# A change to a kernel

A Trainium2 kernel in raw Bass. Each change is traced through the code before it is run; then its result is given, and at the end why.

## The inputs

The reference program's inputs, by name, type and shape:

~~~text
x: float32 [64, 256, 256]
adj: float32 [256, 256]
L0_gnn_W1: float32 [256, 512]
L0_gnn_W2: float32 [512, 1024]
L0_gnn_W3: float32 [1024, 256]
L1_gnn_W1: float32 [256, 128]
L1_gnn_b1: float32 [128]
L1_gnn_W2: float32 [128, 256]
L1_gnn_b2: float32 [256]
~~~

## The kernel

This version passes the check below. Parts that the changes do not touch are left out, as marked.

~~~python
from contextlib import ExitStack
import concourse.bass as bass
from concourse import mybir
F32 = mybir.dt.float32
ALU = mybir.AluOpType
ACT = mybir.ActivationFunctionType
AX = mybir.AxisListType
P = 128
N = 256
NB = N // P
LAST = N - 2
C0 = 16
KS = 20
ROUNDS = 2
REFINE = 2
UNROLL = 15
LN_EPS = 1e-5
HOUSE = 12
TURN = 4 * UNROLL + 4
STURM0 = TURN * ((N - 1) // UNROLL) + 5
STURM = STURM0 + 4
VTURN = 3 * UNROLL + 4
S_UNITS = 8
CONSTS = 14
SLOTS2 = 8
STEPS = 18
LEVELS = 4
NEAR = 1e-12
DEFLATE = 0.45 * 8 * 2.0 ** -24 / 2 ** 0.5
def gnn_spectral_kernel(nc, x, adj, g_w1, g_w2, g_w3, s_w1, s_b1, s_w2, s_b2, out):
    B = x.shape[0]
    F = x.shape[2]
    H1 = g_w1.shape[1]
    H2 = g_w2.shape[1]
    HS = s_w1.shape[1]
    FB, H1B, H2B = F // P, H1 // P, H2 // P
    xrows = x.rearrange("n (b p) f -> n p b f", p=P)
    outrows = out.rearrange("n (b p) f -> n p b f", p=P)
    x1_dram = nc.dram_tensor("x1_dram", (B, N, F), F32, kind="Internal").ap()
    x1rows = x1_dram.rearrange("n (b p) f -> n p b f", p=P)
    with ExitStack() as ctx:
        def sb(name, shape):
            return ctx.enter_context(nc.sbuf_tensor(name, shape, F32))
        def pb(name, shape):
            return ctx.enter_context(nc.psum_tensor(name, shape, F32))
        def sem(name):
            return ctx.enter_context(nc.semaphore(name))
        ones = sb("ones", [P, P])
        ident = sb("ident", [P, NB, N])
        below = sb("below", [P, NB, N])
        cut = sb("cut", [P, KS])
        cut0 = sb("cut0", [P, C0])
        points0 = sb("points0", [P, C0])
        cnt0 = sb("cnt0", [P, C0])
        found0 = sb("found0", [P, NB, 4])
        index = sb("index", [P, NB])
        w1 = sb("w1", [P, FB, H1])
        w2 = sb("w2", [P, H1B, H2])
        w3 = sb("w3", [P, H2B, F])
        v1 = sb("v1", [P, FB, HS])
        v2 = sb("v2", [P, F])
        c1 = sb("c1", [P, 1])
        c2 = sb("c2", [P, F])
        mhalf = sb("mhalf", [P, NB])
        coef = sb("coef", [P, 4, NB])
        tiny = sb("tiny", [P, 1])
        pad = sb("pad", [P, N])
        guard = sb("guard", [P, 2 * NB])
        adj_sb = sb("adj_sb", [P, NB, N])
        adjT = sb("adjT", [P, NB, N])
        weightT = sb("weightT", [P, NB, N])
        A = sb("A", [P, NB, N])
        tmp = sb("tmp", [P, NB, N])
        QT = sb("QT", [P, NB, N])
        prod = sb("prod", [P, NB, N])
        small = sb("small", [P, 16, NB])
        xe = sb("xe", [P, NB, 2])
        u = sb("u", [P, NB])
        un = sb("un", [P, NB])
        pn = sb("pn", [P, NB])
        w = sb("w", [P, NB])
        sc = sb("sc", [P, 12])
        Eb = sb("Eb", [P, N])
        Db = sb("Db", [P, N])
        ne2 = sb("ne2", [P, N])
        Eabs = sb("Eabs", [P, N])
        points = sb("points", [P, NB, KS])
        piv = sb("piv", [P, UNROLL + 1, NB * KS])
        negs = sb("negs", [P, UNROLL, NB * KS])
        nec = sb("nec", [P, UNROLL])
        pinv = sb("pinv", [P, NB * KS])
        cnt = sb("cnt", [P, NB * KS])
        below_j = sb("below_j", [P, NB, KS])
        found = sb("found", [P, NB])
        lo = sb("lo", [P, NB])
        step = sb("step", [P, 1])
        lam = sb("lam", [P, NB])
        ext = sb("ext", [P, 8])
        Y = sb("Y", [P, N, NB])
        qc = sb("qc", [P, UNROLL + 1, 2 * NB])
        rc = sb("rc", [P, UNROLL, 2 * NB])
        nefc = sb("nefc", [P, UNROLL, 2 * NB])
        NEfb = sb("NEfb", [P, N, 2 * NB])
        Qfb = sb("Qfb", [P, N, 2 * NB])
        Rfb = sb("Rfb", [P, N, 2 * NB])
        gam = sb("gam", [P, N, NB])
        gmin = sb("gmin", [P, NB])
        hot = sb("hot", [P, NB, N])
        mul_up = sb("mul_up", [P, NB, N])
        mul_dn = sb("mul_dn", [P, NB, N])
        up = sb("up", [P, NB, N])
        dn = sb("dn", [P, NB, N])
        Z = sb("Z", [P, NB, N])
        Zsq = sb("Zsq", [P, NB, N])
        nrm = sb("nrm", [P, 6, NB])
        lev = sb("lev", [P, 6, NB, 16])
        sgn = sb("sgn", [P, 4, NB])
        thr = sb("thr", [P, 2])
        T = sb("T", [P, NB, N])
        R = sb("R", [P, NB, N])
        E = sb("E", [P, NB, N])
        delta = sb("delta", [P, NB, N])
        winv = sb("winv", [P, NB, N])
        lamrow = sb("lamrow", [P, N])
        Zt = sb("Zt", [P, NB, N])
        U = sb("U", [P, NB, N])
        UT = sb("UT", [P, NB, N])
        xl = sb("xl", [P, 2, NB, F])
        xr = sb("xr", [P, 2, NB, F])
        xin = sb("xin", [P, SLOTS2, NB, F])
        h = sb("h", [P, 2, NB, F])
        h2 = sb("h2", [P, 4, NB, F])
        stat = sb("stat", [P, 2, 6, NB])
        aggT = sb("aggT", [P, 2, FB, N])
        hid = sb("hid", [P, 2, NB, H1])
        agg2T = sb("agg2T", [P, 2, H1B, N])
        hid2T = sb("hid2T", [P, 2, H2B, N])
        g3 = sb("g3", [P, 2, NB, F])
        res = sb("res", [P, 2, NB, F])
        bn = sb("bn", [P, 2, NB, 6])
        mv = sb("mv", [P, 2, NB, 2])
        rs = sb("rs", [P, 2, 4, NB])
        specT = sb("specT", [P, 2, FB, N])
        sh = sb("sh", [P, 2, N])
        so = sb("so", [P, 2, NB, F])
        ps = [pb(f"ps{i}", [P, 512]) for i in range(8)]
        p_sc, p_p, p_u, p_g = ps[0], ps[1], ps[2], ps[3]
        ring = ps[4:8]
        p2 = [ps[0:4], ps[4:8]]
        load_adj, load_w = sem("load_adj"), sem("load_w")
        load_xl = [sem(f"load_xl{i}") for i in range(2)]
        load_xr = [sem(f"load_xr{i}") for i in range(2)]
        load_x1 = [sem(f"load_x1_{i}") for i in range(SLOTS2)]
        consts, transposed, deg_ready, deg_root = sem("consts"), sem("transposed"), sem("deg_ready"), sem("deg_root")
        dis_ready, dis_rows, qt_init, setup_v = sem("dis_ready"), sem("dis_rows"), sem("qt_init"), sem("setup_v")
        col_ready, dots, root, house_v = sem("col_ready"), sem("dots"), sem("root"), sem("house_v")
        u_ready, pcol, prow, urow = sem("u_ready"), sem("pcol"), sem("prow"), sem("urow")
        pn_ready, kappa, grow, qprod, qt_done = sem("pn_ready"), sem("kappa"), sem("grow"), sem("qprod"), sem("qt_done")
        un_ready = sem("un_ready")
        diag_ready, diag_rows, tri_v, sturm_v, vec_v = sem("diag_ready"), sem("diag_rows"), sem("tri_v"), sem("sturm_v"), sem("vec_v")
        lam_ready, lam_top, z_root_in, z_root = sem("lam_ready"), sem("lam_top"), sem("z_root_in"), sem("z_root")
        z_ready, z_turned, zt_ready, u_made, u_saved, ut_saved = (
            sem("z_ready"), sem("z_turned"), sem("zt_ready"), sem("u_made"), sem("u_saved"), sem("ut_saved"))
        ln_sum, ln_mean, ln_sq, ln_p, h_ready = sem("ln_sum"), sem("ln_mean"), sem("ln_sq"), sem("ln_p"), sem("h_ready")
        cnt_ready, cnt_rows = sem("cnt_ready"), sem("cnt_rows")
        gram, tz_ready, e_ready, ze_ready = sem("gram"), sem("tz_ready"), sem("e_ready"), sem("ze_ready")
        w_ready, ln2_p, s_evac = sem("w_ready"), sem("ln2_p"), sem("s_evac")
        unit, evac, x1_ready, x1_saved = sem("unit"), sem("evac"), sem("x1_ready"), sem("x1_saved")
        ln2_v, h2_ready = sem("ln2_v"), sem("h2_ready")
        s_unit, s_agg, s_hid, s_out, fin_ready, stored = (
            sem("s_unit"), sem("s_agg"), sem("s_hid"), sem("s_out"), sem("fin_ready"), sem("stored"))
        LN_AT = (3, 10)
        FROM_ONE = (qprod, house_v, sturm_v, vec_v, evac, x1_ready, s_unit, s_out, fin_ready)
        primer = sb("primer", [P, len(FROM_ONE)])
        block = ctx.enter_context(nc.Block())
        def blocks(k0):
            return range(1 if k0 + 1 >= P else 0, NB)
        WITH_STEPS = LAST // STEPS
        GROUPS = [(0, 3), (3, 6), (6, 8), (8, 11), (11, WITH_STEPS)]
        TAIL = range(STEPS * WITH_STEPS, LAST)
        PAIRS = B // 2
        REFINE_AT, REFINE_EVERY, TURN_AT, VECTORS_AT = 14, 4, 56, 60
        FIRST_ROUND = WITH_STEPS + 4
        UNITS = [(s, j, q) for s, parts in
                 (("agg", 1), ("hid", NB), ("agg2", H1B // 2), ("hid2", H2B // 2), ("g3", 1), ("res", 1))
                 for j in range(2) for q in range(parts)]
        NU = len(UNITS)
        AT = {n: i for i, n in enumerate(UNITS)}
        SIZE = {"agg": 4, "hid": 4, "agg2": 4, "hid2": 8, "g3": 16, "res": 4}
        PARTS = {"agg": 1, "hid": 1, "agg2": 1, "hid2": 2, "g3": 4, "res": 1}
        FRAGS = [(i, p, PARTS[st]) for i, (st, _, _) in enumerate(UNITS) for p in range(PARTS[st])]
        SLOTS = (4, 1, 3)
        WORK = [(i, m, SIZE[st] // (2 if st == "hid" else SIZE[st])) for i, (st, _, _) in enumerate(UNITS)
                for m in range(2 if st == "hid" else SIZE[st])]
        BESIDE = [[[] for _ in SLOTS] for _ in range(STEPS)]
# ... lines 196 to 203 left out
        def completed(slot):
            return [i for i, m in slot if m == (2 if UNITS[i][0] == "hid" else SIZE[UNITS[i][0]]) - 1]
        @block.sync
        def _(sp):
# ... lines 208 to 213 left out
            def load(dst, sems, pair):
                for j in range(2):
                    sp.dma_start(dst[:, j, :, :], xrows[bass.ds(2 * pair + j, 1), :, :, :]
                                 .rearrange("o p b f -> p (o b) f")).then_inc(sems[j], 16)
            def save_pair(pair):
                sp.wait_ge(x1_ready, 2 * pair + 3)
                for j in range(2):
                    sp.dma_start(x1rows[bass.ds(2 * pair + j, 1), :, :, :].rearrange("o p b f -> p (o b) f"),
                                 xr[:, j, :, :]).then_inc(x1_saved, 16)
                sp.wait_ge(x1_saved, 32 * pair + 32)
# ... lines 224 to 234 left out
            def load_one(b, slot):
                sp.dma_start(xin[:, slot, :, :], x1rows[bass.ds(b, 1), :, :, :]
                             .rearrange("o p b f -> p (o b) f")).then_inc(load_x1[slot], 16)
            def store_one(b, slot):
                sp.wait_ge(fin_ready, b + 2)
                sp.dma_start(outrows[bass.ds(b, 1), :, :, :].rearrange("o p b f -> p (o b) f"),
                             xin[:, slot, :, :]).then_inc(stored, 16)
                sp.wait_ge(stored, 16 * b + 16)
# ... lines 243 to 252 left out
        def _(pool):
            pool.memset(ones[:, :], 1.0).then_inc(consts, 1)
            pool.memset(below[:, :, :], 1.0).then_inc(consts, 1)
            pool.memset(ident[:, :, :], 0.0).then_inc(consts, 1)
            pool.memset(mhalf[:, :], -0.5).then_inc(consts, 1)
# ... lines 258 to 263 left out
            pool.affine_select(out=ident[:, :, :], in_=ident[:, :, :], compare_op=ALU.not_equal, fill=1.0, base=0,
                               pattern=[[P, NB], [-1, N]], channel_multiplier=1).then_inc(consts, 1)
            pool.affine_select(out=below[:, :, :], in_=below[:, :, :], compare_op=ALU.is_gt, fill=0.0, base=0,
                               pattern=[[P, NB], [-1, N]], channel_multiplier=1).then_inc(consts, 1)
            pool.iota(cut[:, :], pattern=[[1, KS]], base=1, channel_multiplier=0,
# ... lines 269 to 273 left out
            pool.wait_ge(consts, CONSTS)
            pool.tensor_copy(QT[:, :, :], ident[:, :, :]).then_inc(qt_done, 1)
            def add_product(k, b0):
                pool.wait_ge(qprod, k + 2)
                pool.wait_ge(qt_done, k + 1)
                pool.tensor_tensor(QT[:, b0:NB, :], QT[:, b0:NB, :], prod[:, b0:NB, :], ALU.add).then_inc(qt_done, 1)
            def ln_minus_mean(pair, j):
                st = stat[:, j, :, :]
                n = 2 * pair + j
                pool.wait_ge(ln_sum, n + 1)
                pool.tensor_tensor(st[:, 1, :], st[:, 0, :], coef[:, 0, :], ALU.mult).then_inc(ln_mean, 1)
            def ln_scale(pair, j):
                st = stat[:, j, :, :]
                n = 2 * pair + j
                pool.wait_ge(ln_sq, n + 1)
                pool.tensor_tensor(st[:, 3, :], st[:, 2, :], coef[:, 1, :], ALU.mult).then_inc(ln_p, 1)
                pool.wait_ge(ln_p, 4 * n + 1)
                pool.tensor_tensor(st[:, 3, :], st[:, 3, :], coef[:, 2, :], ALU.add).then_inc(ln_p, 1)
                pool.wait_ge(ln_p, 4 * n + 2)
                pool.tensor_tensor(st[:, 4, :], st[:, 3, :], mhalf[:, :], ALU.pow).then_inc(ln_p, 1)
                pool.wait_ge(ln_p, 4 * n + 3)
                pool.tensor_tensor(st[:, 5, :], st[:, 1, :], st[:, 4, :], ALU.mult).then_inc(ln_p, 1)
            def add_x(pair, j):
                pool.wait_ge(load_xr[j], 16 * pair + 16)
                pool.wait_ge(evac, NU * pair + AT["res", j, 0] + 2)
                pool.tensor_tensor(xr[:, j, :, :], xr[:, j, :, :], res[:, j, :, :], ALU.add).then_inc(x1_ready, 1)
# ... lines 300 to 322 left out
            def ln2_scalars(pair, s):
                b = 2 * pair + s
                pool.wait_ge(ln2_v, 4 * NB * pair + 4 * NB)
                pool.tensor_tensor(rs[:, s, 0, :], mv[:, s, :, 1], coef[:, 2, :], ALU.add).then_inc(ln2_p, 1)
                pool.wait_ge(ln2_p, 4 * b + 1)
                pool.tensor_tensor(rs[:, s, 1, :], rs[:, s, 0, :], mhalf[:, :], ALU.pow).then_inc(ln2_p, 1)
                pool.wait_ge(ln2_p, 4 * b + 2)
                pool.tensor_tensor(rs[:, s, 2, :], mv[:, s, :, 0], rs[:, s, 1, :], ALU.mult).then_inc(ln2_p, 1)
                pool.wait_ge(ln2_p, 4 * b + 3)
                pool.tensor_tensor(rs[:, s, 3, :], rs[:, s, 2, :], coef[:, 3, :], ALU.mult).then_inc(ln2_p, 1)
# ... lines 333 to 336 left out
        def _(act):
            act.wait_ge(deg_ready, 1)
            act.activation(small[:, 3, :], small[:, 2, :], ACT.Sqrt).then_inc(deg_root, 1)
            def step_root(k):
                act.wait_ge(dots, k + 1)
                act.activation(sc[:, 0:1], p_sc[:, 0:1], ACT.Sqrt, bias=tiny[:, 0:1]).then_inc(root, 1)
            def step_product(k, bl):
                act.wait_ge(grow, k + 1)
                act.wait_ge(un_ready, k + 1)
                act.wait_ge(qt_done, k + 1)
                for b in bl:
                    ins = act.activation(prod[:, b, :], p_g[:, 0:N], ACT.Copy, scale=un[:, b:b + 1])
                ins.then_inc(qprod, 1)
            def ln_sums(pair, j):
                act.wait_ge(load_xl[j], 16 * pair + 16)
                for b in range(NB):
                    ins = act.activation(h[:, j, b, :], xl[:, j, b, :], ACT.Copy, accum_out=stat[:, j, 0, b:b + 1])
                ins.then_inc(ln_sum, 1)
            def ln_squares(pair, j):
                act.wait_ge(ln_mean, 2 * pair + j + 1)
                for b in range(NB):
                    ins = act.activation(h[:, j, b, :], xl[:, j, b, :], ACT.Square,
                                         bias=stat[:, j, 1, b:b + 1], accum_out=stat[:, j, 2, b:b + 1])
                ins.then_inc(ln_sq, 1)
            def ln_apply(pair, j):
                act.wait_ge(ln_p, 4 * (2 * pair + j) + 4)
                for b in range(NB):
                    ins = act.activation(h[:, j, b, :], xl[:, j, b, :], ACT.Relu,
                                         bias=stat[:, j, 5, b:b + 1], scale=stat[:, j, 4, b:b + 1])
                ins.then_inc(h_ready, 1)
            LN = (ln_sums, ln_squares, ln_apply)
            def evacuate(pair, i):
                stage, j, q = UNITS[i]
                dst = {"agg": lambda: aggT[:, j, :, :], "hid": lambda: hid[:, j, q:q + 1, :],
                       "agg2": lambda: agg2T[:, j, 2 * q:2 * q + 2, :],
                       "hid2": lambda: hid2T[:, j, 2 * q:2 * q + 2, :],
                       "g3": lambda: g3[:, j, :, :], "res": lambda: res[:, j, :, :]}[stage]()
                act.wait_ge(unit, NU * pair + i + 1)
                if stage == "res":
                    act.wait_ge(x1_ready, 2 * pair + j + 1)
                act.activation(dst.rearrange("p a n -> p (a n)"), ring[i % 4][:, :],
                               ACT.Relu if stage in ("hid", "hid2") else ACT.Copy).then_inc(evac, 1)
# ... lines 379 to 381 left out
            for first, last in GROUPS:
                with act.Fori(first, last) as t:
                    for s in range(STEPS):
                        k = STEPS * t + s
                        step_root(k)
                        for i in completed(BESIDE[s - 1][2]) if s else []:
                            evacuate(t, i)
                        for j, at in enumerate(LN_AT):
                            if 0 <= s - at < 6 and (s - at) % 2 == 0:
                                LN[(s - at) // 2](t + 1, j)
                        for i in completed(BESIDE[s][0]) + completed(BESIDE[s][1]):
                            evacuate(t, i)
# ... lines 394 to 399 left out
            def pair_body(pair, more):
                for i in range(NU):
                    evacuate(pair, i)
                    for j in range(2):
                        if more and AT["hid2", j, 0] <= i < AT["hid2", j, 0] + len(LN):
                            LN[i - AT["hid2", j, 0]](pair + 1, j)
# ... lines 406 to 411 left out
            def normalise(pair, slot):
                for j in range(2):
                    act.wait_ge(ln2_p, 4 * (2 * pair + j) + 4)
                    for r in range(NB):
                        ins = act.activation(h2[:, (slot + j) % 4, r, :], xin[:, slot + j, r, :], ACT.Relu,
                                             bias=rs[:, j, 3, r:r + 1], scale=rs[:, j, 1, r:r + 1])
                    ins.then_inc(h2_ready, 1)
            def second(pair, q, more):
                for j in range(2):
                    act.wait_ge(s_unit, S_UNITS * pair + 2 + j)
                    act.activation(specT[:, j, :, :].rearrange("p a n -> p (a n)"), p2[j][0][:, :],
                                   ACT.Copy).then_inc(s_evac, 1)
                for j in range(2):
                    act.wait_ge(s_unit, S_UNITS * pair + 4 + j)
                    act.activation(sh[:, j, :], p2[j][1][:, 0:N], ACT.Relu, bias=c1[:, 0:1]).then_inc(s_evac, 1)
                if more:
                    normalise(pair + 1, 2 * ((q + 1) % (SLOTS2 // 2)))
# ... lines 429 to 435 left out
        def _(dve):
            count = [0]
            def link(ins):
                count[0] += 1
                ins.then_inc(setup_v, 1)
                dve.wait_ge(setup_v, count[0])
            def flat(t):
                return t[:, :, :].rearrange("p b n -> p (b n)")
            link(dve.memset(tiny[:, :], 1e-30))
            dve.memset(xe[:, :, :], 0.0).then_inc(setup_v, 1)
            dve.memset(u[:, :], 0.0).then_inc(setup_v, 1)
            dve.memset(un[:, :], 0.0).then_inc(setup_v, 1)
            count[0] += 3
            dve.wait_ge(transposed, 1)
            dve.wait_ge(load_adj, 16)
            dve.wait_ge(consts, CONSTS)
            link(dve.tensor_copy(adjT[:, :, :].rearrange("p b n -> p (b n)"), ps[7][:, :]))
            dve.tensor_tensor(weightT[:, :, :], adjT[:, :, :], adjT[:, :, :], ALU.mult).then_inc(w_ready, 1)
            link(dve.tensor_tensor(A[:, :, :], adj_sb[:, :, :], ident[:, :, :], ALU.mult))
            link(dve.tensor_reduce(small[:, 0, :], A[:, :, :], AX.X, ALU.add))
            link(dve.tensor_tensor(tmp[:, :, :], adjT[:, :, :], adj_sb[:, :, :], ALU.add))
            link(dve.tensor_reduce(small[:, 1, :], tmp[:, :, :], AX.X, ALU.add))
            link(dve.tensor_tensor(small[:, 1, :], small[:, 1, :], small[:, 0, :], ALU.subtract))
            dve.tensor_scalar(small[:, 2, :], small[:, 1, :], 1e-30, None, ALU.max).then_inc(deg_ready, 1)
            dve.wait_ge(deg_root, 1)
            link(dve.reciprocal(small[:, 4, :], small[:, 3, :]))
            link(dve.tensor_tensor(small[:, 5, :], small[:, 4, :], small[:, 4, :], ALU.mult))
            link(dve.tensor_tensor(small[:, 5, :], small[:, 5, :], small[:, 2, :], ALU.mult))
            link(dve.tensor_scalar(small[:, 5, :], small[:, 5, :], -0.5, 1.5, ALU.mult, ALU.add))
            link(dve.tensor_tensor(small[:, 4, :], small[:, 4, :], small[:, 5, :], ALU.mult))
            link(dve.tensor_scalar(small[:, 6, :], small[:, 1, :], 0.0, None, ALU.is_gt))
            dve.tensor_tensor(small[:, 7, :], small[:, 4, :], small[:, 6, :], ALU.mult).then_inc(dis_ready, 1)
            dve.wait_ge(dis_ready, 1)
            link(dve.tensor_scalar(small[:, 8, :], small[:, 7, :], -0.5, None, ALU.mult))
            link(dve.tensor_tensor(small[:, 9, :], small[:, 7, :], small[:, 1, :], ALU.mult))
            link(dve.tensor_tensor(small[:, 9, :], small[:, 9, :], small[:, 7, :], ALU.mult))
            link(dve.tensor_scalar(small[:, 9, :], small[:, 9, :], -1.0, None, ALU.add))
            dve.wait_ge(dis_rows, 1)
            for b in range(NB):
                link(dve.scalar_tensor_tensor(tmp[:, b, :], tmp[:, b, :], small[:, 8, b:b + 1], p_p[:, 0:N],
                                              ALU.mult, ALU.mult))
                link(dve.scalar_tensor_tensor(A[:, b, :], ident[:, b, :], small[:, 9, b:b + 1], tmp[:, b, :],
                                              ALU.mult, ALU.add))
            link(dve.tensor_copy(xe[:, :, 1], ident[:, :, 1]))
            def householder(k, k0, bl):
                b0 = bl[0]
                def done(i):
                    dve.wait_ge(house_v, HOUSE * k + i + 1)
                def at(ins):
                    ins.then_inc(house_v, 1)
                dve.wait_ge(house_v, HOUSE * k + 1)
                dve.tensor_tensor(xe[:, b0:NB, 0], A[:, b0:NB, bass.ds(k, 1)].squeeze(2),
                                  below[:, b0:NB, bass.ds(k, 1)].squeeze(2), ALU.mult).then_inc(col_ready, 1)
                dve.wait_ge(root, k + 1)
                at(dve.reciprocal(sc[:, 2:3], sc[:, 0:1]))
                at(dve.tensor_scalar(sc[:, 1:2], p_sc[:, 1:2], 0.0, 0.5, ALU.is_lt, ALU.subtract))
                done(1)
                at(dve.scalar_tensor_tensor(sc[:, 3:4], p_sc[:, 0:1], sc[:, 2:3], sc[:, 0:1], ALU.mult, ALU.add))
                done(3)
                at(dve.tensor_tensor(sc[:, 4:5], sc[:, 3:4], sc[:, 1:2], ALU.mult))
                done(4)
                dve.scalar_tensor_tensor(u[:, b0:NB], xe[:, b0:NB, 1], sc[:, 4:5], xe[:, b0:NB, 0],
                                         ALU.mult, ALU.subtract).then_inc(u_ready, 1)
                at(dve.tensor_scalar(sc[:, 5:6], p_sc[:, 1:2], sc[:, 4:5], sc[:, 4:5], ALU.subtract, ALU.mult))
                done(5)
                at(dve.reciprocal(sc[:, 6:7], sc[:, 5:6]))
                done(6)
                dve.wait_ge(pcol, k + 1)
                dve.tensor_scalar(pn[:, b0:NB], p_u[:, N + b0:N + NB], sc[:, 6:7], None,
                                  ALU.mult).then_inc(pn_ready, 1)
                dve.wait_ge(qprod, k + 1)
                dve.wait_ge(u_ready, k + 1)
                dve.tensor_scalar(un[:, b0:NB], u[:, b0:NB], sc[:, 6:7], None, ALU.mult).then_inc(un_ready, 1)
                at(dve.tensor_copy(xe[:, b0:NB, 1], ident[:, b0:NB, bass.ds(k + 2, 1)].squeeze(2)))
                at(dve.tensor_copy(Eb[:, bass.ds(k, 1)], sc[:, 4:5]))
                dve.wait_ge(prow, k + 1)
                for b in bl:
                    ins = dve.scalar_tensor_tensor(A[:, b, k0:N], p_p[:, k0:N], u[:, b:b + 1], A[:, b, k0:N],
                                                   ALU.mult, ALU.add)
                at(ins)
                dve.wait_ge(kappa, k + 1)
                at(dve.tensor_tensor(sc[:, 7:8], p_sc[:, 4:5], sc[:, 6:7], ALU.mult))
                done(10)
                dve.wait_ge(pn_ready, k + 1)
                at(dve.scalar_tensor_tensor(w[:, b0:NB], u[:, b0:NB], sc[:, 7:8], pn[:, b0:NB],
                                            ALU.mult, ALU.add))
                done(11)
                dve.wait_ge(urow, k + 1)
                for b in bl:
                    ins = dve.scalar_tensor_tensor(A[:, b, k0:N], p_u[:, k0:N], w[:, b:b + 1], A[:, b, k0:N],
                                                   ALU.mult, ALU.add)
                at(ins)
            for first, last in GROUPS:
                with dve.Fori(first, last) as t:
                    for s in range(STEPS):
                        householder(STEPS * t + s, STEPS * first, blocks(STEPS * first))
            for k in TAIL:
                householder(k, k, range(NB - 1, NB))
            dve.wait_ge(house_v, HOUSE * LAST + 1)
            dve.tensor_tensor(tmp[:, :, :], A[:, :, :], ident[:, :, :], ALU.mult).then_inc(diag_ready, 1)
            dve.wait_ge(diag_rows, 1)
            link(dve.tensor_copy(Db[:, :], p_p[:, 0:N]))
            link(dve.tensor_copy(Eb[:, N - 2:N - 1], p_sc[:, 5:6]))
            link(dve.tensor_tensor(ne2[:, :], Eb[:, :], Eb[:, :], ALU.mult))
            link(dve.tensor_scalar(ne2[:, :], ne2[:, :], 1e-30, -1.0, ALU.max, ALU.mult))
            link(dve.tensor_scalar(Eabs[:, :], Eb[:, :], -1.0, None, ALU.mult))
            link(dve.tensor_tensor(Eabs[:, :], Eabs[:, :], Eb[:, :], ALU.max))
            link(dve.tensor_copy(pad[:, 0:N], Eabs[:, :]))
            link(dve.tensor_tensor(pad[:, 1:N], pad[:, 1:N], Eabs[:, 0:N - 1], ALU.add))
            link(dve.tensor_tensor(tmp[:, 0, :], Db[:, :], pad[:, :], ALU.subtract))
            link(dve.tensor_tensor(tmp[:, 1, :], Db[:, :], pad[:, :], ALU.add))
            link(dve.tensor_reduce(ext[:, 0:1], tmp[:, 0, :], AX.X, ALU.min))
            link(dve.tensor_reduce(ext[:, 1:2], tmp[:, 1, :], AX.X, ALU.max))
            link(dve.tensor_tensor(ext[:, 2:3], ext[:, 1:2], ext[:, 0:1], ALU.subtract))
            link(dve.tensor_scalar(ext[:, 3:4], ext[:, 2:3], 5e-4, 1e-6, ALU.mult, ALU.add))
            link(dve.tensor_tensor(ext[:, 4:5], ext[:, 0:1], ext[:, 3:4], ALU.subtract))
            for b in range(NB):
                link(dve.tensor_copy(lo[:, b:b + 1], ext[:, 4:5]))
            link(dve.scalar_tensor_tensor(step[:, :], ext[:, 3:4], 2.0, ext[:, 2:3], ALU.mult, ALU.add))
            def sturm_counts(base, pts, chains, width):
                W = chains * width
                def at(ins):
                    ins.then_inc(sturm_v, 1)
                dve.wait_ge(sturm_v, base)
                at(dve.tensor_scalar(piv[:, UNROLL, 0:W], pts, Db[:, 0:1], -1.0, ALU.subtract, ALU.mult))
                at(dve.memset(negs[:, :, 0:W], 0.0))
                dve.wait_ge(sturm_v, base + 2)
                at(dve.tensor_scalar(negs[:, 0, 0:W], piv[:, UNROLL, 0:W], 0.0, None, ALU.is_lt))
                with dve.Fori(0, (N - 1) // UNROLL) as g:
                    turn = base + 3 + TURN * g
                    dve.wait_ge(sturm_v, turn)
                    at(dve.tensor_scalar(nec[:, :], ne2[:, bass.ds(g * UNROLL, UNROLL)], 1.0, None, ALU.mult))
                    at(dve.tensor_copy(piv[:, 0, 0:W], piv[:, UNROLL, 0:W]))
                    dve.wait_ge(sturm_v, turn + 2)
                    at(dve.tensor_tensor(piv[:, 1:UNROLL + 1, 0:W],
                                         Db[:, bass.ds(g * UNROLL + 1, UNROLL)].unsqueeze(2)
                                         .to_broadcast([P, UNROLL, W]),
                                         pts.unsqueeze(1).to_broadcast([P, UNROLL, W]), ALU.subtract))
                    for c in range(UNROLL):
                        for a in range(chains):
# ... lines 576 to 585 left out
                    dve.wait_ge(sturm_v, turn + TURN - 1)
                    at(dve.scalar_tensor_tensor(negs[:, :, 0:W], piv[:, 1:UNROLL + 1, 0:W], 0.0, negs[:, :, 0:W],
                                                ALU.is_lt, ALU.add))
                dve.wait_ge(sturm_v, base + STURM0 - 2)
                at(dve.tensor_reduce(cnt[:, 0:W], negs[:, :, 0:W].rearrange("p i c -> p c i"), AX.X, ALU.add))
            link(dve.tensor_scalar(step[:, :], step[:, :], 1.0 / (P * C0 + 1), None, ALU.mult))
            dve.scalar_tensor_tensor(points0[:, :], cut0[:, :], step[:, 0:1], ext[:, 4:5].to_broadcast([P, C0]),
# ... lines 593 to 597 left out
            for q in range(4):
                for a in range(NB):
                    ins = dve.tensor_scalar(flat(tmp), ps[q][:, :], index[:, a:a + 1], None, ALU.is_le, ALU.add,
                                            accum_out=found0[:, a, q:q + 1])
                    link(ins)
            link(dve.tensor_reduce(found[:, :], found0[:, :, :], AX.X, ALU.add))
            link(dve.scalar_tensor_tensor(lo[:, :], found[:, :], step[:, 0:1], lo[:, :], ALU.mult, ALU.add))
            with dve.Fori(0, ROUNDS) as r:
                base = r * STURM + STURM0 + 1
                def done(i):
                    dve.wait_ge(sturm_v, base + i)
                def at(ins):
                    ins.then_inc(sturm_v, 1)
                done(0)
                dve.tensor_scalar(step[:, :], step[:, :], 1.0 / (KS + 1), None, ALU.mult).then_inc(sturm_v, 1)
                done(1)
                at(dve.scalar_tensor_tensor(points[:, :, :], cut[:, :].unsqueeze(1).to_broadcast([P, NB, KS]),
                                            step[:, 0:1], lo[:, :].unsqueeze(2).to_broadcast([P, NB, KS]),
                                            ALU.mult, ALU.add))
                sturm_counts(base + 2, points[:, :, :].rearrange("p a c -> p (a c)"), NB, KS)
                M = STURM0 + 1
                done(M)
                at(dve.tensor_tensor(below_j[:, :, :], cnt[:, 0:NB * KS].rearrange("p (a c) -> p a c", a=NB),
                                     index[:, :].unsqueeze(2).to_broadcast([P, NB, KS]), ALU.is_le))
                done(M + 1)
                at(dve.tensor_reduce(found[:, :], below_j[:, :, :], AX.X, ALU.add))
                done(M + 2)
                at(dve.scalar_tensor_tensor(lo[:, :], found[:, :], step[:, 0:1], lo[:, :], ALU.mult, ALU.add))
            dve.wait_ge(sturm_v, STURM * ROUNDS + STURM0 + 1)
            dve.scalar_tensor_tensor(lam[:, :], step[:, 0:1].to_broadcast([P, NB]), 0.5, lo[:, :],
                                     ALU.mult, ALU.add).then_inc(lam_ready, 1)
            dve.wait_ge(lam_ready, 1)
            lam_all = lam[:, :].unsqueeze(1).to_broadcast([P, N, NB])
            link(dve.tensor_tensor(Y[:, :, :], Db[:, :].unsqueeze(2).to_broadcast([P, N, NB]), lam_all, ALU.subtract))
            link(dve.tensor_copy(Qfb[:, :, 0:NB], Y[:, :, :]))
            link(dve.tensor_copy(Qfb[:, :, NB:2 * NB], Y[:, ::-1, :]))
# ... lines 634 to 636 left out
            with dve.Fori(0, (N - 1) // UNROLL) as g:
                turn = VTURN * g + 1
                dve.wait_ge(vec_v, turn)
                dve.tensor_scalar(qc[:, :, :], Qfb[:, bass.ds(g * UNROLL, UNROLL + 1), :], 1.0, None,
                                  ALU.mult).then_inc(vec_v, 1)
                dve.tensor_scalar(nefc[:, :, :], NEfb[:, bass.ds(g * UNROLL, UNROLL), :], 1.0, None,
                                  ALU.mult).then_inc(vec_v, 1)
                for c in range(UNROLL):
                    def done(j):
                        dve.wait_ge(vec_v, turn + 2 + 3 * c + j)
                    done(0)
                    dve.reciprocal(rc[:, c, :], qc[:, c, :]).then_inc(vec_v, 1)
                    done(1)
                    dve.scalar_tensor_tensor(guard[:, :], rc[:, c, :], 1e20, nefc[:, c, :],
                                             ALU.min, ALU.mult).then_inc(vec_v, 1)
                    done(2)
                    dve.tensor_tensor(qc[:, c + 1, :], qc[:, c + 1, :], guard[:, :], ALU.add).then_inc(vec_v, 1)
                dve.wait_ge(vec_v, turn + VTURN - 2)
                dve.tensor_scalar(Qfb[:, bass.ds(g * UNROLL + 1, UNROLL), :], qc[:, 1:UNROLL + 1, :], 1.0, None,
                                  ALU.mult).then_inc(vec_v, 1)
                dve.tensor_scalar(Rfb[:, bass.ds(g * UNROLL, UNROLL), :], rc[:, :, :], 1e20, None,
                                  ALU.min).then_inc(vec_v, 1)
            dve.wait_ge(vec_v, VTURN * ((N - 1) // UNROLL) + 1)
            link(dve.tensor_tensor(gam[:, :, :], Qfb[:, :, 0:NB], Y[:, :, :], ALU.subtract))
            link(dve.tensor_tensor(gam[:, :, :], gam[:, :, :], Qfb[:, ::-1, NB:2 * NB], ALU.add))
            link(dve.tensor_tensor(gam[:, :, :], gam[:, :, :], gam[:, :, :], ALU.mult))
# ... lines 663 to 674 left out
            link(dve.tensor_tensor(Z[:, :, :], up[:, :, :], dn[:, :, :], ALU.add))
            link(dve.tensor_tensor(Z[:, :, :], Z[:, :, :], hot[:, :, :], ALU.subtract))
            link(dve.tensor_tensor(Zsq[:, :, :], Z[:, :, :], Z[:, :, :], ALU.mult))
            dve.tensor_reduce(nrm[:, 0, :], Zsq[:, :, :], AX.X, ALU.add).then_inc(z_root_in, 1)
# ... lines 679 to 691 left out
            for b in range(NB):
                link(dve.tensor_scalar(delta[:, b, :], lamrow[:, :], lam[:, b:b + 1], None, ALU.subtract))
            link(dve.tensor_tensor(tmp[:, :, :], delta[:, :, :], delta[:, :, :], ALU.mult))
            link(dve.tensor_scalar(tmp[:, :, :], tmp[:, :, :], NEAR, None, ALU.add))
# ... lines 696 to 700 left out
            for n in range(REFINE):
                dve.wait_ge(gram, 2 * n + 1)
                link(dve.tensor_copy(flat(up), ps[2][:, :]))
                dve.tensor_tensor(flat(R), flat(ident), ps[1][:, :], ALU.subtract).then_inc(tz_ready, 1)
                dve.wait_ge(tz_ready, n + 1)
                for b in range(NB):
# ... lines 707 to 718 left out
            for level in range(LEVELS, -1, -1):
# ... lines 720 to 744 left out
                link(dve.tensor_scalar(sgn[:, 0, :], sgn[:, 0, :], -1.0, thr[:, 0:1], ALU.mult, ALU.is_gt))
                link(dve.tensor_tensor(sgn[:, 2, :], sgn[:, 2, :], sgn[:, 3, :], ALU.subtract))
                link(dve.tensor_tensor(sgn[:, 2, :], sgn[:, 2, :], sgn[:, 0, :], ALU.mult))
                link(dve.tensor_tensor(sgn[:, 3, :], sgn[:, 3, :], sgn[:, 2, :], ALU.add))
# ... lines 749 to 756 left out
            def statistics(j, slot, turn):
                dve.wait_ge(load_x1[slot], 16 * turn + 16)
                for r in range(NB):
                    dve.bn_stats(bn[:, j, r, :], xin[:, slot, r, :]).then_inc(ln2_v, 1)
            def aggregate(j):
                for r in range(NB):
                    dve.bn_aggr(mv[:, j, r, :], bn[:, j, r, :]).then_inc(ln2_v, 1)
            def add_bias(pair, j):
                dve.wait_ge(s_unit, S_UNITS * pair + 6 + j)
                dve.tensor_tensor(so[:, j, :, :], p2[j][2][:, :].rearrange("p (a n) -> p a n", a=NB),
                                  c2[:, :].unsqueeze(1).to_broadcast([P, NB, F]), ALU.add).then_inc(s_out, 1)
            def add_x1(pair, j, slot):
                dve.wait_ge(s_unit, S_UNITS * pair + 8 + j)
                dve.tensor_tensor(xin[:, slot, :, :], p2[j][3][:, :].rearrange("p (a n) -> p a n", a=NB),
                                  xin[:, slot, :, :], ALU.add).then_inc(fin_ready, 1)
# ... lines 772 to 801 left out
        def _(pe):
# ... lines 803 to 808 left out
            ins.then_inc(transposed, 1)
            def spread(dst, col, rhs, bl):
                for b in bl:
                    ins = pe.matmul(dst, col(b).to_broadcast([P, P]), rhs(b), start=b == bl[0], stop=b == bl[-1])
                return ins
            def row(dst, col, bl):
                for b in bl:
                    ins = pe.transpose(dst[:, P * b:P * b + P], col(b).to_broadcast([P, P]), ident[:, 0, 0:P])
                return ins
            pe.wait_ge(dis_ready, 1)
            row(p_p, lambda b: small[:, 7, b:b + 1], range(NB)).then_inc(dis_rows, 1)
            def group(dst, terms):
                return [(dst, a, b, n == 0, n == len(terms) - 1) for n, (a, b) in enumerate(terms)]
# ... lines 822 to 835 left out
                                                for d in range(H1B)]) for c in range(2)], [])
                if stage == "g3":
                    return sum([group(half[m], [(hid2T[:, j, d, P * m:P * m + P], w3[:, d, :]) for d in range(H2B)])
                                for m in range(NB)], [])
                return sum([group(half[m], [(weightT[:, b, P * m:P * m + P], g3[:, j, b, :]) for b in range(NB)])
                            for m in range(NB)], [])
            BEFORE = {"hid": "agg", "agg2": "hid", "hid2": "agg2", "g3": "hid2", "res": "g3"}
            def unit_waits(pair, i):
                stage, j, _ = UNITS[i]
                if stage == "agg":
                    pe.wait_ge(h_ready, 2 * pair + j + 1)
                    pe.wait_ge(evac, NU * pair + 1)
                else:
                    need = max(n for n, (st, jj, _) in enumerate(UNITS) if st == BEFORE[stage] and jj == j)
                    pe.wait_ge(evac, NU * pair + max(need, i - 4) + 2)
            def work(pair, i, first, last):
                if first == 0:
                    unit_waits(pair, i)
                mms = unit_matmuls(i)
                for dst, a, b, start, stop in mms[first:last]:
                    ins = pe.matmul(dst, a, b, start=start, stop=stop)
                if last == len(mms):
                    ins.then_inc(unit, 1)
            def fragment(pair, f):
                i, part, parts = FRAGS[f]
                n = len(unit_matmuls(i)) // parts
                work(pair, i, n * part, n * part + n)
            def step_dots(k, bl):
                pe.wait_ge(col_ready, k + 1)
                spread(p_sc[:, 0:2], lambda b: xe[:, b, 0:1], lambda b: xe[:, b, :], bl).then_inc(dots, 1)
            def step_product(k, bl):
                pe.wait_ge(u_ready, k + 1)
                for m in bl:
                    for b in bl:
                        ins = pe.matmul(p_u[:, N + m:N + m + 1], A[:, b, P * m:P * m + P], u[:, b:b + 1],
                                        start=b == bl[0], stop=b == bl[-1])
                ins.then_inc(pcol, 1)
            def step_rows(k, bl):
                pe.wait_ge(pn_ready, k + 1)
                row(p_p, lambda b: pn[:, b:b + 1], bl).then_inc(prow, 1)
                spread(p_sc[:, 4:5], lambda b: pn[:, b:b + 1], lambda b: u[:, b:b + 1], bl).then_inc(kappa, 1)
                row(p_u, lambda b: u[:, b:b + 1], bl).then_inc(urow, 1)
                pe.wait_ge(qt_done, k + 1)
                spread(p_g[:, 0:N], lambda b: u[:, b:b + 1], lambda b: QT[:, b, :], bl).then_inc(grow, 1)
            pe.wait_ge(load_w, 16 * 7)
            pe.wait_ge(w_ready, 1)
            for first, last in GROUPS:
                bl = blocks(STEPS * first)
                with pe.Fori(first, last) as t:
                    for s in range(STEPS):
                        k = STEPS * t + s
                        step_dots(k, bl)
                        for i, m in BESIDE[s][0]:
                            work(t, i, m, m + 1)
                        step_product(k, bl)
                        for i, m in BESIDE[s][1]:
                            work(t, i, m, m + 1)
                        step_rows(k, bl)
                        for i, m in BESIDE[s][2]:
                            work(t, i, m, m + 1)
            for k in TAIL:
                step_dots(k, range(NB - 1, NB))
                step_product(k, range(NB - 1, NB))
                step_rows(k, range(NB - 1, NB))
            pe.wait_ge(diag_ready, 1)
            for b in range(NB):
                pe.matmul(p_p[:, 0:N], ones[:, :], tmp[:, b, :], start=b == 0, stop=b == NB - 1)
            pe.matmul(p_sc[:, 5:6], A[:, NB - 1, N - 2:N - 1].to_broadcast([P, P]), ident[:, NB - 1, N - 1:N],
                      start=True, stop=True).then_inc(diag_rows, 1)
            with pe.Fori(WITH_STEPS, FIRST_ROUND) as t:
                for f in range(len(FRAGS)):
                    fragment(t, f)
            pe.wait_ge(cnt_ready, 1)
            for c in range(C0):
                ins = pe.transpose(ps[c // 4][:, P * (c % 4):P * (c % 4) + P], cnt0[:, c:c + 1].to_broadcast([P, P]),
                                   ident[:, 0, 0:P])
            ins.then_inc(cnt_rows, 1)
            with pe.Fori(FIRST_ROUND, PAIRS - 2) as t:
                for f in range(len(FRAGS)):
                    fragment(t, f)
            def product(bank, lhs, rhs):
                for m in range(NB):
                    for b in range(NB):
                        ins = pe.matmul(bank[:, N * m:N * m + N], lhs[:, b, P * m:P * m + P], rhs[:, b, :],
                                        start=b == 0, stop=b == NB - 1)
                return ins
            def eigenvalue_row():
                pe.wait_ge(lam_ready, 1)
                row(ps[3], lambda b: lam[:, b:b + 1], range(NB)).then_inc(lam_top, 1)
            def turn_z(n):
                pe.wait_ge(z_ready, n + 1)
                for b in range(NB):
                    for c in range(NB):
                        ins = pe.transpose(ps[0][:, N * c + P * b:N * c + P * b + P], Z[:, b, P * c:P * c + P],
                                           ident[:, 0, 0:P])
                ins.then_inc(z_turned, 1)
            def gram_and_tz(n):
                pe.wait_ge(zt_ready, n + 1)
                product(ps[1], Zt, Zt)
                product(ps[2], T, Zt).then_inc(gram, 1)
            def ztz(n):
                pe.wait_ge(tz_ready, n + 1)
                product(ps[0], Zt, up).then_inc(gram, 1)
            def correction(n):
                pe.wait_ge(e_ready, n + 1)
                product(ps[1], Z, E)
                product(ps[2], E, Z).then_inc(ze_ready, 1)
            def eigenvectors(_):
                pe.wait_ge(zt_ready, REFINE + 2)
                pe.wait_ge(qt_done, LAST + 1)
                product(ps[1], QT, Zt)
                product(ps[2], Zt, QT).then_inc(u_made, 1)
            eigenvalue_row()
            between = [(turn_z, 0)] + [(part, n) for n in range(REFINE) for part in (gram_and_tz, ztz, correction)]
            BETWEEN = dict(zip(range(REFINE_AT, 2 * len(FRAGS), REFINE_EVERY), between))
# ... lines 951 to 958 left out
            def run(mms):
                for dst, a, b, start, stop in mms:
                    ins = pe.matmul(dst, a, b, start=start, stop=stop)
                return ins
# ... lines 963 to 984 left out
_INS = ["x", "adj", "L0_gnn_W1", "L0_gnn_W2", "L0_gnn_W3", "L1_gnn_W1", "L1_gnn_b1", "L1_gnn_W2", "L1_gnn_b2"]
_OUTS = [((64, 256, 256), "float32")]
def kernel(**inputs):
# ... lines 988 to 993 left out
    for name in _INS:
        a = _np.ascontiguousarray(inputs[name])
        arrays[f"in_{name}_dram"] = a
        args.append(nc.dram_tensor(f"in_{name}_dram", a.shape, _mybir.dt.from_np(a.dtype), kind="ExternalInput").ap())
    for i, (shape, dtype) in enumerate(_OUTS):
        dt = _mybir.dt.from_np(_np.dtype(dtype))
        args.append(nc.dram_tensor(f"out_{i}_dram", shape, dt, kind="ExternalOutput").ap())
# ... lines 1001 to 1004 left out
~~~

## The check

Each version is built for the chip and then run in the instruction-level simulator with its race detector on. The run must end, and the outputs must be finite and agree with the reference within bounds. A version can fail by a data race, a semaphore race, a deadlock, NaN or inf, wrong values, a read of memory that it has not written, or a refusal by the build. The simulator fills memory that was never written with NaN and refuses most reads of bytes that still belong to an earlier tile.

## Change 1, to the kernel above

~~~diff
--- before.py
+++ after.py
@@ -15,7 +15,7 @@
 REFINE = 2
 UNROLL = 15
 LN_EPS = 1e-5
-HOUSE = 12
+HOUSE = 18
 TURN = 4 * UNROLL + 4
 STURM0 = TURN * ((N - 1) // UNROLL) + 5
 STURM = STURM0 + 4
@@ -79,6 +79,9 @@
         un = sb("un", [P, NB])
         pn = sb("pn", [P, NB])
         w = sb("w", [P, NB])
+        col = sb("col", [P, NB])
+        ur = sb("ur", [P, N])
+        dotted = sb("dotted", [P, N])
         sc = sb("sc", [P, 12])
         Eb = sb("Eb", [P, N])
         Db = sb("Db", [P, N])
@@ -155,7 +158,7 @@
         dis_ready, dis_rows, qt_init, setup_v = sem("dis_ready"), sem("dis_rows"), sem("qt_init"), sem("setup_v")
         col_ready, dots, root, house_v = sem("col_ready"), sem("dots"), sem("root"), sem("house_v")
         u_ready, pcol, prow, urow = sem("u_ready"), sem("pcol"), sem("prow"), sem("urow")
-        pn_ready, kappa, grow, qprod, qt_done = sem("pn_ready"), sem("kappa"), sem("grow"), sem("qprod"), sem("qt_done")
+        pn_ready, grow, qprod, qt_done = sem("pn_ready"), sem("grow"), sem("qprod"), sem("qt_done")
         un_ready = sem("un_ready")
         diag_ready, diag_rows, tri_v, sturm_v, vec_v = sem("diag_ready"), sem("diag_rows"), sem("tri_v"), sem("sturm_v"), sem("vec_v")
         lam_ready, lam_top, z_root_in, z_root = sem("lam_ready"), sem("lam_top"), sem("z_root_in"), sem("z_root")
@@ -483,9 +486,6 @@
                     dve.wait_ge(house_v, HOUSE * k + i + 1)
                 def at(ins):
                     ins.then_inc(house_v, 1)
-                dve.wait_ge(house_v, HOUSE * k + 1)
-                dve.tensor_tensor(xe[:, b0:NB, 0], A[:, b0:NB, bass.ds(k, 1)].squeeze(2),
-                                  below[:, b0:NB, bass.ds(k, 1)].squeeze(2), ALU.mult).then_inc(col_ready, 1)
                 dve.wait_ge(root, k + 1)
                 at(dve.reciprocal(sc[:, 2:3], sc[:, 0:1]))
                 at(dve.tensor_scalar(sc[:, 1:2], p_sc[:, 1:2], 0.0, 0.5, ALU.is_lt, ALU.subtract))
@@ -508,23 +508,41 @@
                 dve.tensor_scalar(un[:, b0:NB], u[:, b0:NB], sc[:, 6:7], None, ALU.mult).then_inc(un_ready, 1)
                 at(dve.tensor_copy(xe[:, b0:NB, 1], ident[:, b0:NB, bass.ds(k + 2, 1)].squeeze(2)))
                 at(dve.tensor_copy(Eb[:, bass.ds(k, 1)], sc[:, 4:5]))
+                dve.wait_ge(urow, k + 1)
+                at(dve.tensor_copy(ur[:, k0:N], p_u[:, k0:N]))
+                at(dve.tensor_copy(sc[:, 8:9], p_u[:, bass.ds(k + 1, 1)]))
+                done(9)
                 dve.wait_ge(prow, k + 1)
+                at(dve.tensor_copy(sc[:, 9:10], p_p[:, bass.ds(k + 1, 1)]))
+                at(dve.scalar_tensor_tensor(dotted[:, k0:N], p_p[:, k0:N], 1.0, ur[:, k0:N], ALU.mult, ALU.mult,
+                                            accum_out=sc[:, 10:11]))
+                done(11)
+                at(dve.scalar_tensor_tensor(col[:, b0:NB], u[:, b0:NB], sc[:, 9:10],
+                                            A[:, b0:NB, bass.ds(k + 1, 1)].squeeze(2), ALU.mult, ALU.add))
+                done(12)
+                at(dve.tensor_tensor(sc[:, 7:8], sc[:, 10:11], sc[:, 6:7], ALU.mult))
+                done(14)
+                dve.wait_ge(pn_ready, k + 1)
+                at(dve.scalar_tensor_tensor(w[:, b0:NB], u[:, b0:NB], sc[:, 7:8], pn[:, b0:NB],
+                                            ALU.mult, ALU.add))
+                done(15)
+                at(dve.scalar_tensor_tensor(col[:, b0:NB], w[:, b0:NB], sc[:, 8:9], col[:, b0:NB],
+                                            ALU.mult, ALU.add))
+                done(16)
+                dve.tensor_tensor(xe[:, b0:NB, 0], col[:, b0:NB],
+                                  below[:, b0:NB, bass.ds(k + 1, 1)].squeeze(2), ALU.mult).then_inc(col_ready, 1)
                 for b in bl:
                     ins = dve.scalar_tensor_tensor(A[:, b, k0:N], p_p[:, k0:N], u[:, b:b + 1], A[:, b, k0:N],
                                                    ALU.mult, ALU.add)
                 at(ins)
-                dve.wait_ge(kappa, k + 1)
-                at(dve.tensor_tensor(sc[:, 7:8], p_sc[:, 4:5], sc[:, 6:7], ALU.mult))
-                done(10)
-                dve.wait_ge(pn_ready, k + 1)
-                at(dve.scalar_tensor_tensor(w[:, b0:NB], u[:, b0:NB], sc[:, 7:8], pn[:, b0:NB],
-                                            ALU.mult, ALU.add))
-                done(11)
-                dve.wait_ge(urow, k + 1)
+                done(17)
                 for b in bl:
-                    ins = dve.scalar_tensor_tensor(A[:, b, k0:N], p_u[:, k0:N], w[:, b:b + 1], A[:, b, k0:N],
+                    ins = dve.scalar_tensor_tensor(A[:, b, k0:N], ur[:, k0:N], w[:, b:b + 1], A[:, b, k0:N],
                                                    ALU.mult, ALU.add)
                 at(ins)
+            dve.wait_ge(house_v, 1)
+            link(dve.tensor_copy(col[:, :], A[:, :, 0]))
+            dve.tensor_tensor(xe[:, :, 0], col[:, :], below[:, :, 0], ALU.mult).then_inc(col_ready, 1)
             for first, last in GROUPS:
                 with dve.Fori(first, last) as t:
                     for s in range(STEPS):
@@ -870,11 +888,10 @@
                         ins = pe.matmul(p_u[:, N + m:N + m + 1], A[:, b, P * m:P * m + P], u[:, b:b + 1],
                                         start=b == bl[0], stop=b == bl[-1])
                 ins.then_inc(pcol, 1)
+                row(p_u, lambda b: u[:, b:b + 1], bl).then_inc(urow, 1)
             def step_rows(k, bl):
                 pe.wait_ge(pn_ready, k + 1)
                 row(p_p, lambda b: pn[:, b:b + 1], bl).then_inc(prow, 1)
-                spread(p_sc[:, 4:5], lambda b: pn[:, b:b + 1], lambda b: u[:, b:b + 1], bl).then_inc(kappa, 1)
-                row(p_u, lambda b: u[:, b:b + 1], bl).then_inc(urow, 1)
                 pe.wait_ge(qt_done, k + 1)
                 spread(p_g[:, 0:N], lambda b: u[:, b:b + 1], lambda b: QT[:, b, :], bl).then_inc(grow, 1)
             pe.wait_ge(load_w, 16 * 7)
~~~

### Trace

1. The hunks, in order.
- `HOUSE` 12 → 18: the stride of `house_v` per step.
- New SBUF tensors `col` [128,2], `ur` [128,256], `dotted` [128,256].
- Semaphore `kappa` removed.
- The head of `householder` loses `dve.wait_ge(house_v, HOUSE * k + 1)` and the `xe[:, b0:NB, 0]` write with `col_ready`.
- New VectorE block: copies from `p_u` (ps[2]) and `p_p` (ps[1]) into `ur`, `sc[:, 8:10]`; a dot into `sc[:, 10:11]`; `col`, `w`, `xe[.., 0]`, `col_ready`; the second `A` update reads `ur`. A prologue makes column 0.
- PE: `row(p_u, ...)` with `urow` moves from `step_rows` to the end of `step_product`; the `kappa` spread into `p_sc[:, 4:5]` goes.

2. Does SBUF still fit? The units give H1 = 512 (`hid` fills a 512 bank) and H2B = 8 (`g3` has 16 matmuls); HS is taken as 128. The printed tensors then come to about 51,050 floats a partition, near 199.4 KiB. The change adds 514 floats, 2,056 bytes: near 201.5 KiB against about 208 KiB usable. It fits with about 6 KiB left.

3. Does `HOUSE = 18` match the `at` calls? In order: 1 reciprocal, 2 `sc[1]`, 3 `sc[3]`, 4 `sc[4]`, 5 `sc[5]`, 6 `sc[6]`, 7 `xe[..,1]`, 8 `Eb`, 9 `ur`, 10 `sc[8]`, 11 `sc[9]`, 12 `dotted`/`sc[10]`, 13 `col`, 14 `sc[7]`, 15 `w`, 16 `col`, 17 and 18 the `A` updates. That is 18. `house_v` is in `FROM_ONE`, so `done(i)` waits for 18k + i + 1; the priming lines are left out. For k = 0 `done(17)` is 18; for k = 100 it is 1818; the final wait is 18·254 + 1 = 4573, reached by call 18 of k = 253.

4. Same-engine read-after-write in the new block. `done(9)` covers `ur` before call 12. `done(11)` covers `sc[9]` before call 13. `done(12)` covers `sc[10]` before 14. `done(14)` covers `sc[7]` and `col` before 15. `done(15)` covers `w` and `sc[8]` before 16. `done(16)` covers `col` before the `xe` write, and covers call 13's read of `A` column k+1 before update 17 overwrites it. `done(17)` separates the two updates. Every link has its wait.

5. The removed head wait guarded `A` from step k−1. Now `done(1)` of step k needs 18k + 2, which is all 18 calls of step k−1 plus one more on VectorE. `u_ready` is raised after `done(4)`, so PE's read of `A` in `step_product`, the rewrite of `u`, and the later rewrites of `ur` and `w` all follow updates 17 and 18 of step k−1. The guard survives through `done`.

6. `col_ready` counting. The prologue, after `link(dve.tensor_copy(col[:, :], A[:, :, 0]))`, gives 1, which meets `pe.wait_ge(col_ready, k + 1)` at k = 0. Step k gives k + 2, the value step k+1 needs; step 253 gives an unused 255. `p_sc` is rewritten by `step_dots(k+1)` only after that increment, which follows `done(16)` and so the `p_sc` reads of calls 2, 3 and 5. `sc[0]` is rewritten by ScalarE later still. `kappa` has lost both its increment and its wait.

7. Indices, first writes and values. k0 takes 0, 54, 108, 144, 198, then 252, 253. From k0 = 144 only block 1 is transposed, columns 128 to 255, and the reads `k0:N` and `k + 1` lie inside them. At k = 253, column 254 is in range. `u` is zero on rows up to k, so the dot over `k0:N` equals the old `kappa` sum. `col` = A[:, k+1] + u·pn[k+1] + w·u[k+1] is column k+1 after both updates. `ur`, `col` and `sc[8:11]` are written before being read. Each new instruction has at most one PSUM tensor input, within the one-input limit that the Trainium skill's page "PSUM — Partial Sum Buffer" sets for VectorE. On `accum_out` with `scalar_tensor_tensor` and a register-offset second input, the Trainium skill does not say.

8. The moved `row(p_u, ...)`. PE at k = 0 runs:
`pe.wait_ge(u_ready, 1)`; four matmuls into `p_u[:, 256:258]`; `ins.then_inc(pcol, 1)`; then `row(p_u, ...)`, two transposes into `p_u[:, 0:128]` and `p_u[:, 128:256]`, then `urow`.
VectorE runs: `done(6)`; `dve.wait_ge(pcol, k + 1)`; `dve.tensor_scalar(pn[:, b0:NB], p_u[:, N + b0:N + NB], ...)`.
`p_u` is ps[2], [128,512] fp32, 2 KiB a partition: one bank, and both accesses cover all 128 partitions. Does anything order the `pn` read against the transposes? `pcol` sits on the last matmul, before the transposes, so it says nothing of them. VectorE waits on `urow` only after call 8, four instructions past the `pn` read. PE waits on nothing between `pcol` and `row`. In the passing version this `row` stood behind `pe.wait_ge(pn_ready, k + 1)` at the head of `step_rows`, and `pn_ready` is the completion of that very read; the move put the transposes ahead of that wait. The page "PSUM — Partial Sum Buffer" of the Trainium skill states that a TensorE write and a VectorE read on one bank and quadrant collide even at disjoint columns, and that PSUM is to be guarded by bank, not by address. The columns here are disjoint (0 to 255 against 256 to 257) and the bank is shared. The pair is unordered at k = 0, at k = 100, and at k = 253 (one transpose into columns 128 to 255, read of column 257). This is a PSUM bank conflict.

9. Remaining PSUM uses. Calls 9 and 10 read ps[2] after `wait_ge(urow, k + 1)`, and PE next writes it after `u_ready` of step k+1. Calls 11, 12 and 17 read ps[1] after `prow`; its next write follows `pn_ready` of step k+1. The `p_g` spread goes to ps[3], read by ScalarE as before. The written-bits cleared by the transposes harm no open group, since both `pcol` groups have ended. No wait cycle forms: `urow` needs only `u_ready`, raised earlier in the same step.

10. Weighing. Counts, space, indices and arithmetic close. One fault stands: the transposes into ps[2] are unordered against the `pn` read of ps[2], on every schedule, from step k = 0. A build refusal of the new operand forms would come earlier, but no printed line points to one. The forecast is that the version builds and the race detector stops it on the bank conflict in ps[2] at the first Householder step.

Verdict before the run: it fails with a data race (chance of passing: 14 in 100).

### Result

The version failed with a data race.

~~~text
PsumBankConflict: PSUM bank conflict (core 0): DVE READ(ps2) and the earlier PE WRITE(ps2) both use PSUM bank 2, partitions 0-31, and nothing orders them: the earlier instruction is PE instruction #18 and engine DVE is only synchronized with PE instructions through #16.
Prior Instruction I-12628 :  PE Matmult out=[dt.float32@ps2_set+128:[[512, 128], [1, 128]]] in=[dt.float32@ident_set:[[512, 128], [1, 128]], dt.float32@u_set+1:[[2, 128], [0, 128]]] start_tensor_calc=True stop_tensor_calc=True is_transpose=True tile_size=(128, 128) tile_position=(0, 0)  update:S[urow]++1
Current Instruction I-3429 : DVE TensorScalarPtr wait:S[pcol]>=R[DVE_tmp_3401] out=[dt.float32@pn_set:[[2, 128], [1, 2]]] in=[dt.float32@ps2_set+256:[[512, 128], [1, 2]], dt.float32@sc_set+6:[[12, 128], [1, 1]]] op0=AluOpType.mult reverse0=False op1=AluOpType.bypass reverse1=False apply_transpose=False is_tensor_scalar_addr=False is_scalar_tensor_tensor=False is_tensor_tensor_scan=False negate_second_output=False  update:S[pn_ready]++1
~~~

## Trying a fix

Step 8 found this fault: the DVE READ(ps2) is the `pn` read at `ps2_set+256`, the PE WRITE(ps2), instruction #18, is the transpose at `+128`, and `pcol` synchronises only through #16. The repair must order that read after `urow`; moving VectorE's existing wait keeps the early row.

~~~diff
--- before.py
+++ after.py
@@ -502,4 +502,5 @@
                 done(6)
                 dve.wait_ge(pcol, k + 1)
+                dve.wait_ge(urow, k + 1)
                 dve.tensor_scalar(pn[:, b0:NB], p_u[:, N + b0:N + NB], sc[:, 6:7], None,
                                   ALU.mult).then_inc(pn_ready, 1)
@@ -509,5 +510,4 @@
                 at(dve.tensor_copy(xe[:, b0:NB, 1], ident[:, b0:NB, bass.ds(k + 2, 1)].squeeze(2)))
                 at(dve.tensor_copy(Eb[:, bass.ds(k, 1)], sc[:, 4:5]))
-                dve.wait_ge(urow, k + 1)
                 at(dve.tensor_copy(ur[:, k0:N], p_u[:, k0:N]))
                 at(dve.tensor_copy(sc[:, 8:9], p_u[:, bass.ds(k + 1, 1)]))
~~~

Every read of ps[2] now follows the transposes, and the next write there waits for `u_ready` of the following step. The transposes leave the data in columns 256 and 257 alone. No cycle forms, since `urow` needs only `u_ready`, and `HOUSE` keeps its 18 calls. The remaining risk is what the conflict hid, above all the sum that `accum_out` yields with `scalar_tensor_tensor`; the synchronisation elsewhere closes, so a pass is likely. Chance of passing: 83 in 100.

The patched version passed the check.

The run confirms that `urow` orders the `pn` read behind the transposes, and that the sum from `accum_out` gives outputs within bounds; the patched version was not run on a chip. The patch cures the fault and keeps the early `row`. The try's "must" is too strong: moving the `row` back behind `pe.wait_ge(pn_ready, k + 1)` would also order the pair, but it would take back the early `row`. The patch leaves `dve.wait_ge(pcol, k + 1)` redundant, since `urow` comes later in PE's order.

## Why change 1 failed

The deciding rule is from the page "PSUM — Partial Sum Buffer" that step 8 names: two engines on one bank and quadrant collide even at disjoint columns. Before the change, `pe.wait_ge(pn_ready, k + 1)` stood ahead of the `row`. A chip would be harmed too: that page reports status 1004 and mostly wrong data for colliding readers when the accesses overlap.

The trace in hindsight. Step 8 decided it: it paired the transposes behind `pcol` with the `pn` read of ps[2], named `pn_ready` as the lost guard, and applied the bank rule to disjoint columns.

Step 2 guessed HS = 128, took H1 from the 512-column bank that `hid` fills and H2B from the 16 matmuls of `g3`; step 3 rested on the left-out priming of `house_v`. The first run reached the simulator, so the space question and step 7's doubt on `accum_out` and the register-offset input are settled for the build. The patched version keeps those lines and passes, which bears out their values in the simulator. The trace named no second fault, and the last run showed none.

To carry over. When a matmul or transpose is moved earlier in PE's stream, list the waits it has moved ahead of, and check every VectorE or ScalarE access to the same PSUM bank and quadrant that those waits covered, at any columns.
